# A change to a kernel

A Trainium2 kernel in Tile. Each change is traced through the code before it is run; then its result is given, and at the end why.

## The inputs

From the reference program:

~~~python
kernel_name = 'mk_prb_d2_jaxref_r8_587b2d'
~~~

The reference program's inputs, by name, type and shape:

~~~text
L0_attn_query: float32 [4, 1024, 128]
L0_attn_key: float32 [4, 256, 128]
L0_attn_value: float32 [4, 256, 128]
L0_attn_in_proj_weight: float32 [384, 128]
L0_attn_out_proj_weight: float32 [128, 128]
L0_ffn_w_gate: float32 [352, 128]
L0_ffn_w_up: float32 [352, 128]
L0_ffn_w_down: float32 [128, 352]
L1_attn_Wq: float32 [128, 128]
L1_attn_Wk: float32 [128, 128]
L1_attn_Wv: float32 [128, 128]
L1_attn_Wo: float32 [128, 128]
L1_attn_bo: float32 [128]
L1_attn_Wconv: float32 [128, 128, 3]
L1_ffn_gate_w: float32 [128, 8]
L1_ffn_bias: float32 [8]
L1_ffn_up_w: float32 [8, 128, 512]
L1_ffn_up_b: float32 [8, 512]
L1_ffn_down_w: float32 [8, 512, 128]
L1_ffn_down_b: float32 [8, 128]
L1_ffn_sw_up: float32 [128, 512]
L1_ffn_sb_up: float32 [512]
L1_ffn_sw_down: float32 [512, 128]
L1_ffn_sb_down: float32 [128]
~~~

## The kernel

This version passes the check below. Parts that the changes do not touch are left out, as marked.

~~~python
from contextlib import ExitStack
import concourse.bass as bass
import concourse.tile as tile
from concourse import mybir
from concourse._compat import with_exitstack
from concourse.masks import make_identity
F32 = mybir.dt.float32
I32 = mybir.dt.int32
BF = mybir.dt.bfloat16
AF = mybir.ActivationFunctionType
# ... lines 11 to 16 stand in the diff
class Stream:
    def __init__(self, gen, total):
        self.gen, self.total, self.done, self.live = gen, total, 0.0, True
    def step(self):
        try:
            self.done += next(self.gen) or 0.0
        except StopIteration:
            self.live = False
def weave(*streams):
    streams = [s for s in streams if s is not None]
    while True:
        live = [s for s in streams if s.live]
        if not live:
            return
        min(live, key=lambda s: s.done / s.total).step()
@with_exitstack
def block_kernel(ctx: ExitStack, tc: tile.TileContext, a: dict, out: bass.AP):
    nc = tc.nc
    x_in = a["L0_attn_query"]
    B, T, E = x_in.shape
    H = 16
    D = E // H
    G = 4
    NT = T // P
# ... lines 41 to 58 stand in the diff
    count = [0]
    def mk(pool, shape, dtype, tag):
        count[0] += 1
        return pool.tile(shape, dtype, tag=tag, name=f"{tag}_{count[0]}")
    def const(shape, dtype, tag):
        return mk(cp, shape, dtype, tag)
    def big():
        return mk(p_big, [P, 2, 512], F32, "big")
    def misc():
        return mk(p_misc, [P, 512], F32, "misc")
    ident = const([P, P], F32, "ident")
    make_identity(nc, ident)
    identb = const([P, P], BF, "identb")
    nc.vector.tensor_copy(identb, ident)
    def mask(tag, width, base, step, cm):
        m = const([P, width], BF, tag)
        nc.gpsimd.memset(m, 0.0)
        nc.gpsimd.affine_select(
            out=m, in_=m, pattern=[[step, width]], compare_op=ALU.is_ge,
            fill=NEG, base=base, channel_multiplier=cm,
        )
        return m
    m0_q = mask("m0_q", P, 0, -1, 1)
    m1_q = [mask(f"m1_q{r}", 48, r, -3, 1) for r in range(3)]
    eps_c = const([P, NT, 1], F32, "eps_c")
# ... lines 84 to 91 stand in the diff
    VW = D + 1
    vaugs = []
    for layer, nkt in ((0, NT), (1, -(-TK1 // P))):
        pair = []
        for i in range(2):
            v = const([P, nkt, H * VW + 32], F32, f"vaug{layer}{i}")
            nc.vector.memset(v, 0.0)
            nc.vector.memset(
                v[:, :, : H * VW].rearrange("p j (h r) -> p j h r", r=VW)[:, :, :, D : D + 1], 1.0
            )
            pair.append(v)
        vaugs.append(pair)
    NSQ, NSK = 4, 3
    sqs, sks = [], []
    for i in range(NSQ):
        t_ = const([P, G, 512], BF, f"sq{i}")
        nc.vector.memset(t_, 0.0)
        sqs.append(t_)
    for i in range(NSK):
        t_ = const([P, G, T], BF, f"sk{i}")
        nc.vector.memset(t_, 0.0)
        nc.vector.memset(t_[96:99], 1.0)
        sks.append(t_)
    def load_x(b):
        x = const([P, NT, E], F32, f"x{b}")
        nc.sync.dma_start(out=x, in_=x_in[b].rearrange("(t p) e -> p t e", p=P))
        return x
    xs = [load_x(b) for b in range(B)]
    nat_in = mk(ring, [P, 3, E], F32, "ring")
    nc.sync.dma_start(out=nat_in, in_=a["L0_attn_in_proj_weight"].rearrange("(s p) e -> p s e", p=P))
    nat_wg = mk(ring, [P, 3, E], F32, "ring")
    nat_wu = mk(ring, [P, 3, E], F32, "ring")
    for nat, src in ((nat_wg, a["L0_ffn_w_gate"]), (nat_wu, a["L0_ffn_w_up"])):
        nc.sync.dma_start(out=nat[:, 0:2, :], in_=src[0:256, :].rearrange("(s p) e -> p s e", p=P))
# ... lines 126 to 153 stand in the diff
        return ps[:cols, :rows]
    def plain_w(tag, src):
        w = const([P, E], F32, tag)
        nc.vector.tensor_copy(w, transposed(src, P, P))
        return w
    def quant(dst, src, npart, nb):
        sc = mk(w2, [P, nb], F32, "qsc")[:npart]
        rs = mk(w2, [P, nb], F32, "qrs")[:npart]
        m = mk(w1, [P, nb, 16], F32, "qm")[:npart]
        mi = m.bitcast(I32)
        nc.vector.tensor_reduce(sc, src, axis=AX.X, op=ALU.max, apply_absolute_value=True)
        nc.vector.tensor_scalar(sc, sc, 1.0 / 6.0, 1e-12, ALU.mult, ALU.max)
        nc.vector.reciprocal(rs, sc)
        nc.vector.tensor_scalar(rs, rs, 1.0 - 2.0**-22, None, ALU.mult)
        nc.vector.tensor_tensor(dst, src, rs.unsqueeze(2).to_broadcast([npart, nb, 16]), ALU.mult)
        nc.vector.tensor_scalar(
            mi, dst.bitcast(I32), 0x7F800000, 0x00400000, ALU.bitwise_and, ALU.bitwise_or
        )
        nc.vector.tensor_scalar(m, m, 1.5, None, ALU.max)
        nc.vector.scalar_tensor_tensor(dst, dst, 2.0**-22, m, ALU.mult, ALU.add)
        nc.vector.tensor_tensor(dst, dst, m, ALU.subtract)
        nc.vector.scalar_tensor_tensor(
            dst, dst, 2.0**22, sc.unsqueeze(2).to_broadcast([npart, nb, 16]), ALU.mult, ALU.mult
        )
    def blocks(ap):
        return ap.rearrange("p (n k) -> p n k", k=16)
# ... lines 180 to 182 left out
    wgu = [const([P, INTER], F32, "wg"), const([P, INTER], F32, "wu")]
    for w, nat in zip(wgu, (nat_wg, nat_wu)):
        r = INTER - 256
        full = blocks(nat[:, 0:2, :].rearrange("p s e -> p (s e)"))
        quant(full, full, P, 16)
        quant(blocks(nat[:r, 2, :]), blocks(nat[:r, 2, :]), r, 8)
        for s, (i0, n) in enumerate(ICH):
            nc.scalar.copy(w[:, i0 : i0 + n], transposed(nat[:n, s, :], n, P))
    wd = const([P, len(ICH), E], F32, "wd")
    quant(blocks(nat_wd), blocks(nat_wd), P, INTER // 16)
    for s, (i0, n) in enumerate(ICH):
        nc.scalar.copy(wd[:n, s, :], transposed(nat_wd[:, i0 : i0 + n], P, n))
    def load_nat(name):
        nat = mk(ring, [P, E], F32, "ring")
# ... lines 197 to 201 left out
    wv1 = plain_w("wv1", load_nat("L1_attn_Wv"))
    wo1 = plain_w("wo1", load_nat("L1_attn_Wo"))
    nat_conv = mk(ring, [P, E, 3], F32, "ring")
    nc.sync.dma_start(out=nat_conv, in_=a["L1_attn_Wconv"])
# ... lines 206 to 222 stand in the diff
            nc.vector.bn_aggr(mv[:, t, :], st[:, t, :])
        nc.gpsimd.tensor_tensor(rstd, mv[:, :, 1:2], eps_c, ALU.add)
        nc.gpsimd.tensor_tensor(rstd, rstd, mhalf, ALU.pow)
        for t in range(NT):
            nc.vector.tensor_scalar(
                xn[:, t, :], x[:, t, :], mv[:, t, 0:1], rstd[:, t, :], ALU.subtract, ALU.mult
            )
        return xn
    def transpose_tokens(dst, src):
        for q in range(NT // 4):
            ps = misc()
            for t in range(4):
# ... lines 235 to 248 stand in the diff
            self.tk = TK1 if layer else T
            self.vis = Causal1() if layer else Causal0()
            self.vaug = vaugs[layer][b % 2]
            self.sk = {}
            self.ons = None
        def project(self, wq, wk, wv, srcq, srck):
# ... lines 255 to 279 stand in the diff
                for s_, (j, kp) in enumerate(kts):
                    nc.tensor.matmul(
                        ps[:kp, s_ * P : (s_ + 1) * P], srck[:, j * P : j * P + kp], wv,
                        start=True, stop=True,
                    )
                for kp in (P, kts[-1][1]) if kts[-1][1] < P else (P,):
                    some = [(s_, j) for s_, (j, n) in enumerate(kts) if n == kp]
                    s0, j1, n = some[0][0], some[0][1], len(some)
                    nc.vector.tensor_copy(
                        self.vaug[:kp, j1 : j1 + n, : H * VW].rearrange(
                            "p j (h r) -> p j h r", r=VW
                        )[:, :, :, 0:D],
                        ps[:kp, s0 * P : (s0 + n) * P].rearrange("p (j h d) -> p j h d", h=H, d=D),
                    )
                yield 1
    class Causal0:
        def by_query(self, i):
            return (i + 1) * P, i * P, m0_q
        def by_key(self, c):
            for j in range(4 * c + 4):
                q0 = max(c * 512, j * P)
                yield j, P, q0, P if j >= 4 * c else 0, 0, -1
    class Causal1:
# ... lines 303 to 315 left out
    class Unit:
        def __init__(self, ph, g, c):
            self.ph, self.g, self.c = ph, g, c
        def load(self):
            ph, g, c = self.ph, self.g, self.c
# ... lines 321 to 344 left out
        def maxima(self):
            sq, sk, c = self.sq, self.sk, self.c
            neg = mk(w2, [P, G, 4], F32, "neg")
            for t in range(4):
                kc, k0, m = self.ph.vis.by_query(4 * c + t)
                nh = 4 if kc <= 256 else 2 if kc <= 512 else 1
                for h0 in range(0, G, nh):
# ... lines 352 to 358 left out
                    for hh in range(nh):
                        h = h0 + hh
                        lhs = sq[:96, h, t * P : (t + 1) * P]
                        for n0 in range(0, kc, 512):
                            n1 = min(n0 + 512, kc)
# ... lines 364 to 370 left out
                    nc.vector.tensor_reduce(
                        neg[:, h0 : h0 + nh, t : t + 1], pv_[:, :, :kc],
                        axis=AX.X, op=ALU.max, negate=True,
# ... lines 374 to 377 left out
            flat = neg.rearrange("p h t -> p (h t)")
# ... lines 379 to 391 left out
        def weighted(self):
            ph, g, c, sq, sk = self.ph, self.g, self.c, self.sq, self.sk
            pv = mk(p_pv, [P, 512], F32, "pv")
            keys = list(ph.vis.by_key(c))
            def front(key):
                j, kp, q0, w, base, cm = key
# ... lines 398 to 400 left out
                for h0 in range(0, G, nh):
# ... lines 402 to 405 left out
                    for hh in range(nh):
                        nc.tensor.matmul(
                            ps[:kp, hh, :n], sk[:, h0 + hh, j * P : j * P + kp],
                            sq[:, h0 + hh, q0 - c * 512 : 512], start=True, stop=True,
                        )
                    nc.scalar.activation(pr[:kp, :, :n], ps[:kp, :, :n], AF.Exp, scale=SCALE)
                    if w:
                        nc.gpsimd.affine_select(
                            out=pr[:kp, :, :w], in_=pr[:kp, :, :w], pattern=[[0, nh], [1, w]],
                            compare_op=ALU.is_ge, fill=0.0, base=base, channel_multiplier=cm,
                        )
                    out_ += [pr[:, hh, :] for hh in range(nh)]
                    yield nh * n
                queue.append((key, out_))
            def back(key, prs):
                j, kp, q0, w, base, cm = key
                n = (c + 1) * 512 - q0
                for h in range(G):
                    h9 = (g * G + h) * VW
                    nc.tensor.matmul(
                        pv[32 * h : 32 * h + 32, q0 - c * 512 : 512],
                        ph.vaug[:kp, j, h9 : h9 + 32], prs[h][:kp, :n],
# ... lines 428 to 430 left out
            for key in keys:
                yield from front(key)
                if len(queue) > 1:
                    back(*queue.pop(0))
            while queue:
                back(*queue.pop(0))
# ... lines 437 to 443 stand in the diff
                    ps[:, t * P : (t + 1) * P], osb[:, t * P : (t + 1) * P], ident
                )
            v = ps.rearrange("p (t h r) -> p t h r", r=32, h=G)
            rs = mk(w2, [P, 4, G, 1], F32, "rsum")
            nc.vector.reciprocal(rs, v[:, :, :, D : D + 1])
            nc.vector.tensor_tensor(
                ph.ons[:, 4 * c : 4 * c + 4, 4 * g : 4 * g + 4, :],
                v[:, :, :, 0:D], rs.to_broadcast([P, 4, G, D]), ALU.mult,
            )
            yield 0
            if g == G - 1:
                self.finish()
        def finish(self):
            ph, c = self.ph, self.c
            wo = wo1 if ph.layer else wo0
            x = xs[ph.b]
            ps = misc()
            for t in range(4):
                nc.tensor.transpose(
                    ps[:, t * P : (t + 1) * P],
                    ph.ons[:, 4 * c + t, :, :].rearrange("p h d -> p (h d)"), ident,
                )
            oT = mk(w2, [P, 512], F32, "osb")
            nc.scalar.copy(oT, ps)
            ps = misc()
            for t in range(4):
                nc.tensor.matmul(
                    ps[:, t * P : (t + 1) * P], oT[:, t * P : (t + 1) * P], wo, start=True, stop=True
                )
# ... lines 473 to 506 stand in the diff
            yield 1
            for t in (tp, tp + 1):
                ps = misc()
                hq = mk(w2, [P, len(ICH), P], F32, "hq")
                for s, (i0, n) in enumerate(ICH):
                    nc.tensor.transpose(ps[:n, s * P : (s + 1) * P], hh[:, t % 2, i0 : i0 + n], ident)
                full = INTER // P
                nc.scalar.copy(hq[:, :full, :], ps[:, : full * P].rearrange("p (s q) -> p s q", q=P))
                n = ICH[-1][1]
                nc.scalar.copy(hq[:n, full, :], ps[:n, full * P : (full + 1) * P])
                ps = misc()
                for s, (i0, n) in enumerate(ICH):
                    nc.tensor.matmul(
                        ps[:, :E], hq[:n, s, :], wd[:n, s, :], start=s == 0, stop=s == len(ICH) - 1
# ... lines 521 to 536 stand in the diff
        x3 = xnT[:, : 3 * n].rearrange("p (n r) -> p n r", r=3)
        for r in range(3):
            nc.tensor.matmul(ps[:, :n], wconv[:, r, :], x3[:, :, r], start=r == 0, stop=r == 2)
        nc.vector.tensor_copy(kt[:, 0:1], xnT[:, 0:1])
# ... lines 541 to 645 stand in the diff
    order = [ph0[0], ph0[1], ph1[0], ph0[2], ph1[1], ph0[3], ph1[2], ph1[3]]
    units = [Unit(ph, g, c) for ph in order for g in range(G) for c in range(NC)]
    N, LEAD, U = len(units), 2, G * NC
    where = {id(ph): i * U for i, ph in enumerate(order)}
# ... lines 650 to 673 stand in the diff
            best = None
            for s in main:
                if s.live and (best is None or s.done / s.total < best[0]):
                    best = (s.done / s.total, s)
            for n0, n1, s in side:
                if s.live:
                    f = s.done / s.total * (n1 - n0 + 1) - (n - n0)
                    if (f < 1.0 or n >= n1) and (best is None or f < best[0]):
                        best = (f, s)
# ... lines 683 to 692 stand in the diff
    import concourse.bacc as _bacc
    import concourse.tile as _tile
    from concourse import mybir as _mybir
    from concourse.bass_utils import run_bass_kernel_spmd as _run
    nc = _bacc.Bacc("TRN2", target_bir_lowering=False, num_devices=1)
    arrays, args = {}, {}
# ... lines 699 to 709 stand in the diff
        block_kernel(tc, args, out)
    r = _run(nc, [arrays], core_ids=[0])
    return r.results[0]["out_0_dram"]
~~~

## The check

Each version is built for the chip and then run in the instruction-level simulator with its race detector on. The run must end, and the outputs must be finite and agree with the reference within bounds. A version can fail by a data race, a semaphore race, a deadlock, NaN or inf, wrong values, a read of memory that it has not written, or a refusal by the build. The simulator fills memory that was never written with NaN and refuses most reads of bytes that still belong to an earlier tile. Tile gives a tile its slot at its first write; tiles of one tag take their slots in the order in which the code first writes them, while other ready work may be reordered; a deadlock over slots is found when the kernel is built.

## Change 1, to the kernel above

~~~diff
--- before.py
+++ after.py
@@ -11,6 +11,7 @@
 ALU = mybir.AluOpType
 AX = mybir.AxisListType
 PSUM = bass.MemoryType.PSUM
+AFTER = mybir.DependencyInfo(mybir.DependencyClass.Sync, mybir.DependencyReason.DATA)
 P = 128
 NEG = -1e30
 EPS = 1e-5
@@ -41,18 +42,26 @@
     NC = T // 512
     INTER = a["L0_ffn_w_gate"].shape[0]
     TK1 = (T - 3) // 3 + 2
-    NE = a["L1_ffn_up_w"].shape[0]
-    IE = a["L1_ffn_up_w"].shape[2]
+    NE = a["L1_ffn_gate_w"].shape[1]
+    IE = a["L1_ffn_sw_up"].shape[1]
     NI = IE // P
     ICH = [(i, min(P, INTER - i)) for i in range(0, INTER, P)]
     SCALE = float(D) ** -0.5
+    WROW = a["wall"].shape[1]
+    GROUPS = [(0, 1), (2, 3)]
+    ntiles = lambda nb: (2 * T * nb + NE * (P - 1)) // P
+    MAXT = max(ntiles(len(g_)) for g_ in GROUPS)
     cp = ctx.enter_context(tc.tile_pool(name="const", bufs=1))
     w1 = ctx.enter_context(tc.tile_pool(name="w1", bufs=1))
     w2 = ctx.enter_context(tc.tile_pool(name="w2", bufs=2))
     ring = ctx.enter_context(tc.tile_pool(name="ring", bufs=4))
-    wst = ctx.enter_context(tc.tile_pool(name="wst", bufs=B))
-    dram = ctx.enter_context(tc.tile_pool(name="dram", bufs=2, space=bass.MemoryType.DRAM))
-    dramw = ctx.enter_context(tc.tile_pool(name="dramw", bufs=B, space=bass.MemoryType.DRAM))
+    xk = ctx.enter_context(tc.tile_pool(name="xk", bufs=2))
+    spl = ctx.enter_context(tc.tile_pool(name="spl", bufs=6))
+    gp = ctx.enter_context(tc.tile_pool(name="gp", bufs=1))
+    wring = ctx.enter_context(tc.tile_pool(name="wring", bufs=5))
+    hring = ctx.enter_context(tc.tile_pool(name="hring", bufs=4))
+    dram = ctx.enter_context(tc.tile_pool(name="dram", bufs=3, space=bass.MemoryType.DRAM))
+    dram1 = ctx.enter_context(tc.tile_pool(name="dram1", bufs=1, space=bass.MemoryType.DRAM))
     p_big = ctx.enter_context(tc.tile_pool(name="p_big", bufs=3, space=PSUM))
     p_misc = ctx.enter_context(tc.tile_pool(name="p_misc", bufs=1, space=PSUM))
     p_pv = ctx.enter_context(tc.tile_pool(name="p_pv", bufs=1, space=PSUM))
@@ -84,8 +93,19 @@
     nc.gpsimd.memset(eps_c, EPS)
     mhalf = const([P, NT, 1], F32, "mhalf")
     nc.gpsimd.memset(mhalf, -0.5)
-    ones_row = const([1, P], F32, "ones_row")
-    nc.gpsimd.memset(ones_row, 1.0)
+    ones_b = const([P, P], BF, "ones_b")
+    nc.vector.memset(ones_b, 1.0)
+    below = const([P, P], BF, "below")
+    nc.gpsimd.affine_select(
+        out=below, in_=ones_b, pattern=[[1, P]], compare_op=ALU.is_gt,
+        fill=0.0, base=0, channel_multiplier=-1,
+    )
+    zrow = const([P, 1, P], F32, "zrow")
+    nc.vector.memset(zrow, 0.0)
+    iota_p = const([P, 1], F32, "iota_p")
+    nc.gpsimd.iota(iota_p, [[0, 1]], base=0, channel_multiplier=1, allow_small_or_imprecise_dtypes=True)
+    iota_j = const([P, MAXT], F32, "iota_j")
+    nc.gpsimd.iota(iota_j, [[1, MAXT]], base=0, channel_multiplier=0, allow_small_or_imprecise_dtypes=True)
     rev = const([P, NT, NE], F32, "rev")
     for e in range(NE):
         nc.gpsimd.memset(rev[:, :, e : e + 1], float(NE - e))
@@ -126,28 +146,18 @@
         nc.sync.dma_start(out=nat[: INTER - 256, 2, :], in_=src[256:INTER, :])
     nat_wd = mk(ring, [P, INTER], F32, "ring")
     nc.sync.dma_start(out=nat_wd, in_=a["L0_ffn_w_down"])
-    upw = const([P, NE + 1, IE], F32, "upw")
-    downw = const([P, NE + 1, NI, E], F32, "downw")
-    nc.gpsimd.dma_start(out=upw[:, NE, :], in_=a["L1_ffn_sw_up"])
-    nc.gpsimd.dma_start(out=downw[:, NE, :, :], in_=a["L1_ffn_sw_down"].rearrange("(c p) h -> p c h", p=P))
-    for e in range(0, NE, 4):
-        nc.gpsimd.dma_start(
-            out=upw[:, e : e + 4, :], in_=a["L1_ffn_up_w"][e : e + 4].rearrange("e h i -> h e i")
-        )
-    for e in range(0, NE, 4):
-        nc.gpsimd.dma_start(
-            out=downw[:, e : e + 4, :, :].rearrange("p e c h -> p (e c) h"),
-            in_=a["L1_ffn_down_w"][e : e + 4].rearrange("e (c p) h -> p (e c) h", p=P),
-        )
+    s_up = const([P, IE], F32, "s_up")
+    s_down = const([P, NI, E], F32, "s_down")
+    nc.gpsimd.dma_start(out=s_up, in_=a["L1_ffn_sw_up"])
+    nc.gpsimd.dma_start(out=s_down, in_=a["L1_ffn_sw_down"].rearrange("(c p) h -> p c h", p=P))
     gate_w = const([P, NE], F32, "gate_w")
     nc.sync.dma_start(out=gate_w, in_=a["L1_ffn_gate_w"])
-    gate_b = const([1, NE], F32, "gate_b")
-    nc.sync.dma_start(out=gate_b, in_=a["L1_ffn_bias"].unsqueeze(0))
+    gate_b = const([NE, 1], F32, "gate_b")
+    nc.sync.dma_start(out=gate_b, in_=a["L1_ffn_bias"].unsqueeze(1))
     bo_bc = const([P, E], F32, "bo_bc")
     nc.sync.dma_start(out=bo_bc, in_=a["L1_attn_bo"].unsqueeze(0).to_broadcast([P, E]))
-    db9 = const([NE + 1, E], F32, "db9")
-    nc.sync.dma_start(out=db9[0:NE, :], in_=a["L1_ffn_down_b"])
-    nc.sync.dma_start(out=db9[NE : NE + 1, :], in_=a["L1_ffn_sb_down"].unsqueeze(0))
+    sb_bc = const([P, E], F32, "sb_bc")
+    nc.sync.dma_start(out=sb_bc, in_=a["L1_ffn_sb_down"].unsqueeze(0).to_broadcast([P, E]))
     def transposed(src, rows, cols):
         ps = misc()
         nc.tensor.transpose(ps[:cols, :rows], src, ident[:rows, :rows])
@@ -206,17 +216,15 @@
     wconv = const([P, 3, E], F32, "wconv")
     for r in range(3):
         nc.vector.tensor_copy(wconv[:, r, :], transposed(nat_conv[:, :, r], P, P))
-    NB = (NE + 1) * NI
-    nat_ub = mk(ring, [NB, P], F32, "ring")
-    nc.sync.dma_start(out=nat_ub[0 : NE * NI, :], in_=a["L1_ffn_up_b"].rearrange("e (c p) -> (e c) p", p=P))
-    nc.sync.dma_start(out=nat_ub[NE * NI : NB, :], in_=a["L1_ffn_sb_up"].rearrange("(c p) -> c p", p=P))
-    upb = const([P, NB], F32, "upb")
-    nc.vector.tensor_copy(upb, transposed(nat_ub, NB, P))
-    def layernorm(x):
+    nat_ub = mk(ring, [NI, P], F32, "ring")
+    nc.sync.dma_start(out=nat_ub, in_=a["L1_ffn_sb_up"].rearrange("(c p) -> c p", p=P))
+    s_ub = const([P, NI], F32, "s_ub")
+    nc.vector.tensor_copy(s_ub, transposed(nat_ub, NI, P))
+    def layernorm(x, pool, tag):
         st = mk(w1, [P, NT, 6], F32, "lnst")
         mv = mk(w1, [P, NT, 2], F32, "lnmv")
         rstd = mk(w1, [P, NT, 1], F32, "lnrs")
-        xn = mk(w2, [P, NT, E], F32, "xn")
+        xn = mk(pool, [P, NT, E], F32, tag)
         for t in range(NT):
             nc.vector.bn_stats(st[:, t, :], x[:, t, :])
         for t in range(NT):
@@ -235,14 +243,15 @@
                 nc.tensor.transpose(ps[:, t * P : (t + 1) * P], src[:, 4 * q + t, :], ident)
             nc.scalar.copy(dst[:, q * 512 : (q + 1) * 512], ps)
             yield 1
-    def split3(ps, n, tag):
-        s = mk(w1, [P, 3, T], BF, tag)
-        r = mk(w1, [P, T], F32, "resid")
-        nc.scalar.copy(s[:, 0, :n], ps)
-        nc.vector.tensor_tensor(r[:, :n], ps, s[:, 0, :n], ALU.subtract)
-        nc.scalar.copy(s[:, 1, :n], r[:, :n])
-        nc.vector.tensor_tensor(s[:, 2, :n], r[:, :n], s[:, 1, :n], ALU.subtract)
-        return s
+    def split3(ps, n, dst, parts):
+        r = mk(w1, [P, 512], F32, "resid")[:, :n]
+        sp = [mk(spl, [P, 512], BF, "spl")[:, :n] for _ in range(3)]
+        nc.scalar.copy(sp[0], ps)
+        nc.vector.tensor_tensor(r, ps, sp[0], ALU.subtract)
+        nc.scalar.copy(sp[1], r)
+        nc.vector.tensor_tensor(sp[2], r, sp[1], ALU.subtract)
+        for i in range(parts):
+            nc.sync.dma_start(out=dst(i), in_=sp[i % 3])
     class Phase:
         def __init__(self, layer, b):
             self.layer, self.b = layer, b
@@ -255,25 +264,15 @@
             tk = self.tk
             self.drq = mk(dram, [H, 3, D, T], BF, "drq")
             self.drk = mk(dram, [H, 5, D, T], BF, "drk")
-            ps = big()
-            for c in range(NC):
-                nc.tensor.matmul(
-                    ps[:, c, :], wq, srcq[:, c * 512 : (c + 1) * 512], start=True, stop=True
-                )
-            s = split3(ps.rearrange("p c n -> p (c n)"), T, "qsplit")
-            for i in range(3):
-                nc.sync.dma_start(out=self.drq[:, i], in_=s[:, i, :])
-            yield 1
-            ps = big()
-            for c0 in range(0, tk, 512):
-                n = min(512, tk - c0)
-                nc.tensor.matmul(
-                    ps[:, c0 // 512, :n], wk, srck[:, c0 : c0 + n], start=True, stop=True
-                )
-            s = split3(ps.rearrange("p c n -> p (c n)")[:, :tk], tk, "ksplit")
-            for i in range(5):
-                nc.sync.dma_start(out=self.drk[:, i, :, :tk], in_=s[:, i % 3, :tk])
-            yield 1
+            for w, src, n_all, dr, parts in (
+                (wq, srcq, T, self.drq, 3), (wk, srck, tk, self.drk, 5)
+            ):
+                for c0 in range(0, n_all, 512):
+                    n = min(512, n_all - c0)
+                    ps = misc()
+                    nc.tensor.matmul(ps[:, :n], w, src[:, c0 : c0 + n], start=True, stop=True)
+                    split3(ps[:, :n], n, lambda i: dr[:, i, :, c0 : c0 + n], parts)
+                    yield 1
             for j0 in range(0, tk, 512):
                 ps = misc()
                 kts = [(j, min(P, tk - j * P)) for j in range(j0 // P, min(j0 // P + 4, -(-tk // P)))]
@@ -437,7 +436,7 @@
             osb = mk(w2, [P, 512], F32, "osb")
             nc.scalar.copy(osb, pv)
             if ph.ons is None:
-                ph.ons = mk(w2, [P, NT, H, D], F32, "on")
+                ph.ons = mk(w1, [P, NT, H, D], F32, "on")
             ps = misc()
             for t in range(4):
                 nc.tensor.transpose(
@@ -473,34 +472,33 @@
             xc = x[:, 4 * c : 4 * c + 4, :].rearrange("p t e -> p (t e)")
             nc.vector.tensor_tensor(xc, xc, ps, ALU.add)
     def before0(ph, state):
-        xn = layernorm(xs[ph.b])
+        xn = layernorm(xs[ph.b], w2, "xn")
         state["xn"] = xn
         yield 1
-        xnT = mk(w2, [P, T], F32, "xnT")
+        xnT = mk(w1, [P, T], F32, "xnT")
         yield from transpose_tokens(xnT, xn)
         yield from ph.project(wq0, wk0, wv0, xnT, xnT)
     def ffn0(b, state):
         x, xn = xs[b], state["xn"]
-        xq = mk(w1, [P, NT, E], F32, "xq")
         flat = blocks(xn.rearrange("p t e -> p (t e)"))
-        quant(blocks(xq.rearrange("p t e -> p (t e)")), flat, P, T // 16)
+        for i in range(2):
+            half = flat[:, i * T // 32 : (i + 1) * T // 32, :]
+            quant(half, half, P, T // 32)
         yield 1
-        xqT = mk(w2, [P, T], F32, "xnT")
-        yield from transpose_tokens(xqT, xq)
+        xqT = mk(w1, [P, T], F32, "xqT")
+        yield from transpose_tokens(xqT, xn)
         for tp in range(0, NT, 2):
-            hh = mk(w2, [P, 2, INTER], F32, "hh")
+            hh = mk(w1, [P, 2, INTER], F32, "hh")
             for t in (tp, tp + 1):
                 ps = big()
                 for s in range(2):
                     nc.tensor.matmul(
                         ps[:, s, :INTER], xqT[:, t * P : (t + 1) * P], wgu[s], start=True, stop=True
                     )
-                sg = mk(w2, [P, INTER], F32, "sg")
-                nc.scalar.activation(sg, ps[:, 0, :INTER], AF.Tanh, scale=0.5)
-                nc.vector.scalar_tensor_tensor(sg, sg, 1.0, ps[:, 0, :INTER], ALU.add, ALU.mult)
-                nc.vector.scalar_tensor_tensor(
-                    hh[:, t % 2, :], sg, 0.5, ps[:, 1, :INTER], ALU.mult, ALU.mult
-                )
+                h = hh[:, t % 2, :]
+                nc.scalar.activation(h, ps[:, 0, :INTER], AF.Tanh, scale=0.5)
+                nc.vector.scalar_tensor_tensor(h, h, 1.0, ps[:, 0, :INTER], ALU.add, ALU.mult)
+                nc.vector.scalar_tensor_tensor(h, h, 0.5, ps[:, 1, :INTER], ALU.mult, ALU.mult)
                 yield 1
             hb = blocks(hh.rearrange("p t i -> p (t i)"))
             quant(hb, hb, P, 2 * INTER // 16)
@@ -521,16 +519,15 @@
                     )
                 nc.vector.tensor_tensor(x[:, t, :], x[:, t, :], ps[:, :E], ALU.add)
                 yield 1
-    def before1(ph, state):
+    def before1(ph, state, grp):
         x = xs[ph.b]
-        xn = layernorm(x)
+        xn = layernorm(x, xk, "xn2")
+        state["xn2"] = xn
         nc.gpsimd.tensor_tensor(x, x, bo_bc.unsqueeze(1).to_broadcast([P, NT, E]), ALU.add)
         yield 1
-        xnT = mk(w2, [P, T], F32, "xnT")
+        xnT = mk(w1, [P, T], F32, "xn2T")
         yield from transpose_tokens(xnT, xn)
         state["xn2T"] = xnT
-        state["xd"] = mk(dramw, [P, T], F32, "xd")
-        nc.sync.dma_start(out=state["xd"], in_=xnT)
         kt = mk(w1, [P, TK1], F32, "ktmp")
         ps = misc()
         n = TK1 - 1
@@ -541,105 +538,248 @@
         nc.vector.tensor_copy(kt[:, 1:TK1], ps[:, :n])
         yield 1
         yield from ph.project(wq1, wk1, wv1, xnT, kt)
-        yield from routing(state)
-    def routing(state):
+        yield from grp.route(ph.b, xnT)
+    class Group:
+        def __init__(self, batches):
+            self.batches = batches
+            self.nt = nt = NT * len(batches)
+            self.tiles = ntiles(len(batches))
+            self.o = mk(gp, [P, 2, nt, NE], F32, "g_o")
+            self.w = mk(gp, [P, 2, nt, 1], F32, "g_w")
+            self.m = mk(gp, [P, nt + 1, NE], BF, "g_m")
+            nc.gpsimd.memset(self.m[:, nt, :], 0.0)
+            self.xs = mk(dram1, [self.tiles * P, E], F32, f"xs{batches[0]}")
+            self.ys = mk(dram1, [self.tiles * P, E], F32, f"ys{batches[0]}")
+            self.cleared = nc.gpsimd.dma_start(
+                out=self.xs.rearrange("(t p) e -> p t e", p=P),
+                in_=zrow.to_broadcast([P, self.tiles, E]),
+            )
+        def route(self, b, xnT):
+            t0 = NT * self.batches.index(b)
+            ps = misc()
+            for c in range(NC):
+                pg = big()[:NE, 0, :]
+                nc.tensor.matmul(
+                    pg, gate_w, xnT[:, c * 512 : (c + 1) * 512], start=True, stop=True
+                )
+                sT = mk(w1, [P, 512], F32, "resid")[:NE]
+                nc.scalar.activation(sT, pg, AF.Sigmoid, bias=gate_b)
+                for t in range(4):
+                    nc.tensor.transpose(
+                        ps[:, (4 * c + t) * NE : (4 * c + t + 1) * NE],
+                        sT[:, t * P : (t + 1) * P], ident[:NE, :NE],
+                    )
+            shape = [P, NT, NE]
+            s = mk(w1, shape, F32, "rt_s")
+            nc.vector.tensor_copy(s, ps[:, : NT * NE].rearrange("p (t e) -> p t e", e=NE))
+            yield 1
+            m1, m2 = (self.w[:, k, t0 : t0 + NT, :] for k in range(2))
+            o1, o2 = (self.o[:, k, t0 : t0 + NT, :] for k in range(2))
+            top = mk(w1, [P, NT, 1], F32, "rt_top")
+            s2 = mk(w1, shape, F32, "rt_s2")
+            def first_largest(dst, m, v):
+                nc.vector.tensor_reduce(m, v, axis=AX.X, op=ALU.max)
+                nc.vector.tensor_tensor(dst, v, m.to_broadcast(shape), ALU.is_equal)
+                nc.vector.tensor_tensor(dst, dst, rev, ALU.mult)
+                nc.vector.tensor_reduce(top, dst, axis=AX.X, op=ALU.max)
+                nc.vector.tensor_tensor(dst, dst, top.to_broadcast(shape), ALU.is_equal)
+            first_largest(o1, m1, s)
+            nc.vector.scalar_tensor_tensor(s2, o1, -4.0, s, ALU.mult, ALU.add)
+            first_largest(o2, m2, s2)
+            nc.vector.tensor_tensor(self.m[:, t0 : t0 + NT, :], o1, o2, ALU.add)
+            nc.vector.scalar_tensor_tensor(top, m1, 1e-6, m2, ALU.add, ALU.add)
+            nc.vector.reciprocal(top, top)
+            nc.vector.tensor_tensor(m1, m1, top, ALU.mult)
+            nc.vector.tensor_tensor(m2, m2, top, ALU.mult)
+            yield 1
+        def plan(self):
+            nt, nj = self.nt, self.tiles
+            ps = misc()[:, : (nt + 1) * NE].rearrange("p (t e) -> p t e", e=NE)
+            nc.tensor.matmul(ps, below, self.m, start=True, stop=False)
+            for t in range(nt):
+                nc.tensor.matmul(
+                    ps[:, t + 1 :, :], ones_b,
+                    self.m[:, t : t + 1, :].to_broadcast([P, nt - t, NE]),
+                    start=False, stop=t == nt - 1,
+                )
+            yield 1
+            ni = mk(w1, [P, NE], I32, "pl_ni")
+            nf = mk(w1, [P, NE], F32, "pl_nf")
+            en = mk(w1, [P, 1, NE], F32, "pl_en")
+            nc.vector.tensor_scalar(ni, ps[:, nt, :], float(P - 1), None, ALU.add)
+            nc.vector.tensor_scalar(ni, ni, 7, None, ALU.arith_shift_right)
+            nc.vector.tensor_copy(nf, ni)
+            nc.vector.tensor_copy(en[:, :, 0], nf[:, 0:1])
+            for e in range(1, NE):
+                nc.vector.tensor_tensor(en[:, :, e], en[:, :, e - 1], nf[:, e : e + 1], ALU.add)
+            st = mk(w1, [P, 1, NE], F32, "pl_st")
+            nc.vector.tensor_tensor(st[:, 0, :], en[:, 0, :], nf, ALU.subtract)
+            slot = mk(w1, [P, nt, NE], F32, "pl_slot")
+            nc.vector.scalar_tensor_tensor(
+                slot, st.to_broadcast([P, nt, NE]), float(P), ps[:, :nt, :], ALU.mult, ALU.add
+            )
+            self.rows = mk(gp, [P, 2, nt], I32, "g_rows")
+            row = mk(w1, [P, nt, 1], F32, "pl_row")
+            for k in range(2):
+                nc.vector.tensor_tensor(self.o[:, k], self.o[:, k], slot, ALU.mult)
+                nc.vector.tensor_reduce(row, self.o[:, k], axis=AX.X, op=ALU.add)
+                nc.vector.tensor_copy(self.rows[:, k, :], row[:, :, 0])
+            cmp = mk(w1, [P, MAXT, NE], F32, "ktmp")[:, :nj]
+            ex = mk(w1, [P, MAXT, 1], F32, "pl_ex")[:, :nj]
+            nc.vector.tensor_tensor(
+                cmp, iota_j[:, :nj].unsqueeze(2).to_broadcast([P, nj, NE]),
+                en.to_broadcast([P, nj, NE]), ALU.is_ge,
+            )
+            nc.vector.tensor_reduce(ex, cmp, axis=AX.X, op=ALU.add)
+            nc.vector.tensor_scalar(ex, ex, float(NE - 1), float(P), ALU.min, ALU.mult)
+            self.wrows = mk(gp, [P, MAXT], I32, "g_wrows")
+            nc.vector.tensor_scalar(self.wrows[:, :nj], ex[:, :, 0], iota_p, None, ALU.add)
+            yield 1
+        def scatter(self, states):
+            key = f"scatter{self.batches[0]}"
+            moves = []
+            for bi, b in enumerate(self.batches):
+                xn = states[b]["xn2"]
+                for t in range(NT):
+                    for k in range(2):
+                        i = bi * NT + t
+                        m = nc.gpsimd.indirect_dma_start(
+                            out=self.xs,
+                            out_offset=bass.IndirectOffsetOnAxis(
+                                ap=self.rows[:, k, i : i + 1], axis=0
+                            ),
+                            in_=xn[:, t, :], in_offset=None,
+                        )
+                        tc.declare_no_dep(m.ins, group=key, reason="distinct rows")
+                        tc.add_to_no_dep_group(key, m.ins)
+                        tc.add_manual_dep(m.ins, self.cleared.ins.name, AFTER, reason="cleared first")
+                        moves.append(m)
+                    if t % 4 == 3:
+                        yield 1
+            done = nc.gpsimd.memset(mk(gp, [P, 1], F32, "g_done"), 0.0)
+            for m in moves:
+                tc.add_manual_dep(done.ins, m.ins.name, AFTER, reason="all rows are there")
+            tc.declare_fence(done.ins, group=key)
+            self.scattered = done
+        def experts(self):
+            for j0 in range(0, self.tiles, 4):
+                nj = min(4, self.tiles - j0)
+                xg = mk(w2, [P, 4, E], F32, "xg")
+                ld = nc.sync.dma_start(
+                    out=xg[:, :nj, :],
+                    in_=self.xs[j0 * P : (j0 + nj) * P].rearrange("(t p) e -> p t e", p=P),
+                )
+                tc.add_manual_dep(ld.ins, self.scattered.ins.name, AFTER, reason="all rows are there")
+                ws = []
+                for j in range(j0, j0 + nj):
+                    w = mk(wring, [P, WROW], F32, "wexp")
+                    nc.gpsimd.indirect_dma_start(
+                        out=w, out_offset=None, in_=a["wall"],
+                        in_offset=bass.IndirectOffsetOnAxis(ap=self.wrows[:, j : j + 1], axis=0),
+                    )
+                    ws.append(w)
+                ps = misc()
+                for t in range(nj):
+                    nc.tensor.transpose(ps[:, t * P : (t + 1) * P], xg[:, t, :], ident)
+                xT = mk(w2, [P, 4, P], F32, "xgT")
+                nc.vector.tensor_copy(
+                    xT[:, :nj, :], ps[:, : nj * P].rearrange("p (t n) -> p t n", n=P)
+                )
+                yield 1
+                hs = []
+                for t0 in range(0, nj, 2):
+                    pu = big()
+                    for t in range(t0, min(t0 + 2, nj)):
+                        for c in range(NI):
+                            nc.tensor.matmul(
+                                pu[:, t - t0, c * P : (c + 1) * P],
+                                ws[t][:, c * P : (c + 1) * P], xT[:, t, :], start=True, stop=True,
+                            )
+                        h = mk(hring, [P, NI, P], F32, "hact")
+                        for c in range(NI):
+                            nc.scalar.activation(
+                                h[:, c, :], pu[:, t - t0, c * P : (c + 1) * P], AF.Gelu,
+                                bias=ws[t][:, 2 * IE + c : 2 * IE + c + 1],
+                            )
+                        hs.append(h)
+                ps = misc()
+                y = mk(w2, [P, 4, E], F32, "xg")
+                for t in range(nj):
+                    for c in range(NI):
+                        nc.tensor.matmul(
+                            ps[:, t * P : (t + 1) * P], hs[t][:, c, :],
+                            ws[t][:, IE + c * P : IE + (c + 1) * P],
+                            start=c == 0, stop=c == NI - 1,
+                        )
+                    nc.vector.tensor_tensor(
+                        y[:, t, :], ps[:, t * P : (t + 1) * P], ws[t][:, 2 * IE + NI :], ALU.add
+                    )
+                nc.sync.dma_start(
+                    out=self.ys[j0 * P : (j0 + nj) * P].rearrange("(t p) e -> p t e", p=P),
+                    in_=y[:, :nj, :],
+                )
+                yield 1
+        def combine(self, b, state):
+            x = xs[b]
+            acc = mk(w1, [P, NT, E], F32, "acc")
+            nc.sync.dma_start(out=acc, in_=state["acc"])
+            bi = self.batches.index(b)
+            for t in range(NT):
+                for k in range(2):
+                    yk = mk(w2, [P, E], F32, "yk")
+                    i = bi * NT + t
+                    nc.gpsimd.indirect_dma_start(
+                        out=yk, out_offset=None, in_=self.ys,
+                        in_offset=bass.IndirectOffsetOnAxis(ap=self.rows[:, k, i : i + 1], axis=0),
+                    )
+                    nc.vector.scalar_tensor_tensor(
+                        acc[:, t, :], yk, self.w[:, k, i, :], acc[:, t, :], ALU.mult, ALU.add
+                    )
+                if t % 2 == 1:
+                    yield 1
+            mx = mk(w1, [P, NT, 1], F32, "mx")
+            nc.vector.tensor_reduce(mx, acc, axis=AX.X, op=ALU.max, apply_absolute_value=True)
+            nc.vector.tensor_scalar(mx, mx, 0.1, 1e-6, ALU.mult, ALU.add)
+            nc.vector.reciprocal(mx, mx)
+            nc.vector.tensor_scalar(mx, mx, 0.1, None, ALU.mult)
+            for t in range(NT):
+                nc.vector.scalar_tensor_tensor(
+                    acc[:, t, :], acc[:, t, :], mx[:, t, :], x[:, t, :], ALU.mult, ALU.add
+                )
+            nc.sync.dma_start(out=out[b].rearrange("(t p) e -> p t e", p=P), in_=acc)
+            yield 1
+    def shared(state):
         xnT = state["xn2T"]
-        ps = misc()
-        for t in range(NT):
-            dst = ps[:, t * NE : (t + 1) * NE]
-            nc.tensor.matmul(dst, xnT[:, t * P : (t + 1) * P], gate_w, start=True, stop=False)
-            nc.tensor.matmul(dst, ones_row, gate_b, start=False, stop=True)
-        shape = [P, NT, NE]
-        s = mk(w1, shape, F32, "rt_s")
-        nc.scalar.activation(s, ps[:, : NT * NE].rearrange("p (t e) -> p t e", e=NE), AF.Sigmoid)
-        m1 = mk(w1, [P, NT, 1], F32, "rt_m1")
-        m2 = mk(w1, [P, NT, 1], F32, "rt_m2")
-        top = mk(w1, [P, NT, 1], F32, "rt_top")
-        o1 = mk(w1, shape, F32, "rt_o1")
-        o2 = mk(w1, shape, F32, "rt_o2")
-        s2 = mk(w1, shape, F32, "rt_s2")
-        def first_largest(dst, m, v):
-            nc.vector.tensor_reduce(m, v, axis=AX.X, op=ALU.max)
-            nc.vector.tensor_tensor(dst, v, m.to_broadcast(shape), ALU.is_equal)
-            nc.vector.tensor_tensor(dst, dst, rev, ALU.mult)
-            nc.vector.tensor_reduce(top, dst, axis=AX.X, op=ALU.max)
-            nc.vector.tensor_tensor(dst, dst, top.to_broadcast(shape), ALU.is_equal)
-        first_largest(o1, m1, s)
-        nc.vector.scalar_tensor_tensor(s2, o1, -4.0, s, ALU.mult, ALU.add)
-        first_largest(o2, m2, s2)
-        nc.vector.tensor_tensor(o1, o1, o2, ALU.add)
-        nc.vector.tensor_tensor(o1, o1, s, ALU.mult)
-        nc.vector.scalar_tensor_tensor(m1, m1, 1e-6, m2, ALU.add, ALU.add)
-        nc.vector.reciprocal(m1, m1)
-        w9 = mk(wst, [P, NT, NE + 1], F32, "w9")
-        nc.gpsimd.memset(w9[:, :, NE : NE + 1], 1.0)
-        nc.vector.tensor_tensor(w9[:, :, 0:NE], o1, m1.to_broadcast(shape), ALU.mult)
-        ps = big()
-        for t in range(NT):
-            nc.tensor.transpose(
-                ps[: NE + 1, t // 4, (t % 4) * P : (t % 4 + 1) * P], w9[:, t, :], ident
+        state["acc"] = mk(dram, [P, NT, E], F32, "acc")
+        for c2 in range(NC):
+            hs = []
+            for i0 in range(0, NI, 2):
+                ps = big()
+                for i in range(2):
+                    nc.tensor.matmul(
+                        ps[:, i, :], s_up[:, (i0 + i) * P : (i0 + i + 1) * P],
+                        xnT[:, c2 * 512 : (c2 + 1) * 512], start=True, stop=True,
+                    )
+                for i in range(2):
+                    h = mk(hring, [P, NI, P], F32, "hact").rearrange("p c n -> p (c n)")
+                    nc.scalar.activation(
+                        h, ps[:, i, :], AF.Gelu, bias=s_ub[:, i0 + i : i0 + i + 1]
+                    )
+                    hs.append(h)
+            ps = misc()
+            for t in range(4):
+                for i in range(NI):
+                    nc.tensor.matmul(
+                        ps[:, t * P : (t + 1) * P], hs[i][:, t * P : (t + 1) * P],
+                        s_down[:, i, :], start=i == 0, stop=i == NI - 1,
+                    )
+            acc = mk(w2, [P, 4, E], F32, "xg")
+            nc.vector.tensor_tensor(
+                acc, ps.rearrange("p (t e) -> p t e", e=E),
+                sb_bc.unsqueeze(1).to_broadcast([P, 4, E]), ALU.add,
             )
-        w9T = mk(w1, [P, T], F32, "resid")[: NE + 1]
-        nc.vector.tensor_copy(w9T, ps[: NE + 1].rearrange("p c n -> p (c n)"))
-        drw = mk(dramw, [NE + 1, T], F32, "drw")
-        nc.sync.dma_start(out=drw, in_=w9T)
-        state["w9"], state["w9T"] = w9, drw
-        yield 1
-    def experts(b, state):
-        x, w9 = xs[b], state["w9"]
-        xnT = mk(w2, [P, T], F32, "xnT")
-        nc.sync.dma_start(out=xnT, in_=state["xd"])
-        w9T = mk(w1, [P, T], F32, "resid")[: NE + 1]
-        nc.sync.dma_start(out=w9T, in_=state["w9T"])
-        acc = mk(w2, [P, NT, E], F32, "xn")
-        for e in [NE, *range(NE)]:
-            hs = []
-            for ic in range(NI):
-                ps = big()
-                for c in range(NC):
-                    nc.tensor.matmul(
-                        ps[:, c, :], upw[:, e, ic * P : (ic + 1) * P],
-                        xnT[:, c * 512 : (c + 1) * 512], start=True, stop=True,
-                    )
-                h = mk(ring, [P, T], F32, "ring")
-                col = e * NI + ic
-                nc.scalar.activation(
-                    h, ps.rearrange("p c n -> p (c n)"), AF.Gelu, bias=upb[:, col : col + 1]
-                )
-                hs.append(h)
-                yield 1
-            ps = big()
-            po = ps.rearrange("p c (t e) -> p (c t) e", e=E)
-            for t in range(NT):
-                for ic in range(NI):
-                    nc.tensor.matmul(
-                        po[:, t, :], hs[ic][:, t * P : (t + 1) * P], downw[:, e, ic, :],
-                        start=ic == 0, stop=ic == NI - 1 and e < NE,
-                    )
-                if e == NE:
-                    nc.tensor.matmul(
-                        po[:, t, :], w9T[:, t * P : (t + 1) * P], db9, start=False, stop=True
-                    )
-                if t % 4 == 3:
-                    yield 1
-            if e == NE:
-                nc.vector.tensor_copy(acc, po)
-            else:
-                for t in range(NT):
-                    nc.vector.scalar_tensor_tensor(
-                        acc[:, t, :], po[:, t, :], w9[:, t, e : e + 1], acc[:, t, :], ALU.mult, ALU.add
-                    )
+            nc.sync.dma_start(out=state["acc"][:, 4 * c2 : 4 * c2 + 4, :], in_=acc)
             yield 1
-        mx = mk(w1, [P, NT, 1], F32, "mx")
-        nc.vector.tensor_reduce(mx, acc, axis=AX.X, op=ALU.max, apply_absolute_value=True)
-        nc.vector.tensor_scalar(mx, mx, 0.1, 1e-6, ALU.mult, ALU.add)
-        nc.vector.reciprocal(mx, mx)
-        nc.vector.tensor_scalar(mx, mx, 0.1, None, ALU.mult)
-        for t in range(NT):
-            nc.vector.scalar_tensor_tensor(
-                acc[:, t, :], acc[:, t, :], mx[:, t, :], x[:, t, :], ALU.mult, ALU.add
-            )
-        nc.sync.dma_start(out=out[b].rearrange("(t p) e -> p t e", p=P), in_=acc)
     st0, st1 = [{} for _ in range(B)], [{} for _ in range(B)]
     ph0 = [Phase(0, b) for b in range(B)]
     ph1 = [Phase(1, b) for b in range(B)]
@@ -650,24 +790,51 @@
     fillers = []
     def filler(n0, n1, gen, total):
         fillers.append((n0, n1, Stream(gen, float(total))))
+    groups = []
     for b in range(1, B):
         w = where[id(ph0[b])]
-        filler(max(0, w - 7), w - 2, before0(ph0[b], st0[b]), 7)
+        filler(max(0, w - 7), w - 2, before0(ph0[b], st0[b]), 9)
     for b in range(B):
         w = where[id(ph0[b])]
         filler(w, w + 7, ffn0(b, st0[b]), 23)
-        w = where[id(ph1[b])]
-        filler(w - 6 if b < 3 else w - 6, w - 2, before1(ph1[b], st1[b]), 10)
+    def group_of(b):
+        for g_ in groups:
+            if b in g_.batches:
+                return g_
+        groups.append(Group(next(bs for bs in GROUPS if b in bs)))
+        return groups[-1]
+    def block1(b):
+        yield from before1(ph1[b], st1[b], group_of(b))
+        yield from shared(st1[b])
+    def plan(bs):
+        grp = group_of(bs[0])
+        yield from grp.plan()
+        yield from grp.scatter(st1)
+    def experts(bs):
+        yield from group_of(bs[0]).experts()
+    def combine(b):
+        yield from group_of(b).combine(b, st1[b])
+    for b in range(B):
+        w0 = where[id(ph0[b])] + 10
+        filler(w0, min(where[id(ph1[b])] - 2, w0 + 5), block1(b), 12)
+    filler(25, 26, plan((0, 1)), 6)
+    filler(27, 45, experts((0, 1)), 20)
+    filler(46, 47, combine(0), 5)
+    filler(48, 49, combine(1), 5)
+    filler(55, 55, plan((2, 3)), 6)
+    filler(56, 65, experts((2, 3)), 20)
+    filler(66, 66, combine(2), 5)
+    filler(67, 67, combine(3), 5)
     for _ in before0(ph0[0], st0[0]):
         pass
     units[0].load()
-    for n in range(N + LEAD):
+    for n in range(N + LEAD + 2):
         if n + 1 < N:
             units[n + 1].load()
         main = []
         if n < N:
             main.append(Stream(units[n].maxima(), units[n].max_total()))
-        if n >= LEAD:
+        if LEAD <= n < N + LEAD:
             main.append(Stream(units[n - LEAD].weighted(), units[n - LEAD].exp_total()))
         side = [f for f in fillers if f[0] <= n and f[2].live]
         while True:
@@ -683,10 +850,10 @@
             if best is None:
                 break
             best[1].step()
-    for b in range(B):
-        for _ in experts(b, st1[b]):
-            pass
+    for n0, n1, s in fillers:
+        assert not s.live and s.done == s.total, (n0, n1, s.done, s.total)
 _UNUSED = ("L0_attn_key", "L0_attn_value")
+_STACKED = ("L1_ffn_up_w", "L1_ffn_down_w", "L1_ffn_up_b", "L1_ffn_down_b")
 _OUT = ((4, 1024, 128), "float32")
 def kernel(**inputs):
     import numpy as _np
@@ -699,11 +866,28 @@
     for name, v in inputs.items():
         if name in _UNUSED:
             continue
+        if name in _STACKED:
+            continue
         v = _np.ascontiguousarray(v)
         arrays[f"in_{name}_dram"] = v
         args[name] = nc.dram_tensor(
             f"in_{name}_dram", v.shape, _mybir.dt.from_np(v.dtype), kind="ExternalInput"
         ).ap()
+    uw, dw, ub, db = (_np.asarray(inputs[n]) for n in _STACKED)
+    ne, h, i = uw.shape
+    wall = _np.concatenate(
+        [
+            uw.reshape(ne, h, 128, i // 128).transpose(0, 1, 3, 2).reshape(ne * 128, i),
+            dw.reshape(ne * 128, i // 128 * h),
+            ub.reshape(ne * 128, i // 128),
+            _np.repeat(db, 128, axis=0),
+        ],
+        axis=1,
+    )
+    arrays["in_wall_dram"] = wall
+    args["wall"] = nc.dram_tensor(
+        "in_wall_dram", wall.shape, _mybir.dt.from_np(wall.dtype), kind="ExternalInput"
+    ).ap()
     shape, dtype = _OUT
     out = nc.dram_tensor("out_0_dram", shape, _mybir.dt.from_np(_np.dtype(dtype)), kind="ExternalOutput").ap()
     with _tile.TileContext(nc) as tc:
~~~

### Trace

1. Hunks in order.
- `AFTER`: a Sync dependency constant.
- Sizes and pools: `GROUPS`, `ntiles`, `MAXT`; pools xk, spl, gp, wring, hring, dram (3), dram1.
- Constants: `ones_b`, `below`, `zrow`, `iota_p`, `iota_j`.
- Weights: stacked expert tiles removed; `s_up`, `s_down`, `sb_bc`, `gate_b` as [NE,1].
- `split3`/`project`: chunks of 512 through `misc`, "spl" and "resid".
- `on`, `xnT`, `xqT`, `hh` move to w1; quant runs in place on `xn`.
- `Group`: route, plan, scatter, experts, combine; also `shared`.
- Filler schedule, loop to N+LEAD+2, and the host array `wall`.

2. Sizes. B=4, T=1024, E=128, so NT=8 and NC=2. `shared` writes a 512-wide activation into "hact" [P,NI,P] flattened, which needs NI=4, IE=512. Taking NE=8 as the example: ntiles(2) = (4096+1016)//128 = 39. The padded count, the sum of ceil(n_e/128), is at most 39, so rows end at 4991 in a 4992-row tile. This closes for any NE, because the formula is that bound.

3. `wall` layout. Up column c·128+p holds hidden p·4+c after the transpose. Row p of `dw.reshape(ne*128, ...)` holds hidden 4p..4p+3, so block c in lane p is hidden 4p+c. `ub.reshape(ne*128, 4)` agrees. The widths are 512+512+4+128=1156, and the kernel reads `2 * IE + c` for the bias and `2 * IE + NI :` for the last 128. Permutation and offsets agree.

4. `project`. T yields chunks 0 and 512; TK1=342 yields one chunk of 342. The lambda over `c0`, `n`, `dr` is called before the loop moves. Every `misc` bank is read before the yield. Six spl slots serve two calls. The live "drq" tiles at n=34–39 are ph1[1] (loaded through n=38), ph0[3] and ph1[2], exactly three. At n=18–23 they are ph1[0], ph0[2] and ph1[1]. Closed.

5. Schedule. U=8; ph0 starts at 0, 8, 24, 40 and ph1 at 16, 32, 48, 56. block1 runs 10–14, 18–23, 34–39, 50–54. A phase's last weighted unit falls at start+9, so `finish` for ph0[0] is traced at n=9, before block1(0) at 10. ph1[3] loads at n=55, after 54. finish(ph1[3]) is at 65 and combine(3) at 67; the loop reaches 67. A filler with `n >= n1` remains eligible until it is dead, so deadlines hold.

6. Yield totals against the assert. before0: 1+2+4+2=9. block1: 1+2+1+(2+1+1)+2+2=12. plan plus scatter: 2+4=6. experts: ten groups of two =20. combine: 4+1=5. All equal the declared totals. The code after the last yield of scatter runs in the step that ends the generator, before experts starts at 27.

7. Routing. `pg` is [8,512], sigmoid bias [8,1] on the same partitions, then eight transposes into one misc tile, copied to `s` before the yield. `m1·1/(m1+1e-6+m2)` equals the old weight. `m` holds 0 or 1, exact in BF16.

8. Plan arithmetic. `below` keeps j>p, so as lhsT it gives an exclusive prefix over lanes. The first matmul has start=True over all (16+1)·8=136 columns; column block 16 is zero from `memset(self.m[:, nt, :], 0.0)`. Trip t=0 adds tile 0's totals to blocks 1..16; t=8 adds to 9..16; t=15 to 16 alone. By the Trainium skill's PSUM page the first flag clears the bits and later matmuls without it accumulate where bits are set, and the last flag changes nothing. Block 16 is the total. `(n+127)>>7` gives tile counts; `en` is their running sum, and counting `j >= en[e]` gives the expert, clipped to 7. `wrows` ≤ 1023, inside the 1024 rows of `wall`.

9. Does plan's misc tile, kept across `yield 1` with one slot, deadlock? Another stream may trace a misc write between. That write waits for the plan's reads: `tensor_scalar(ni, ps[:, nt, :]...` and the `slot` instruction. These need only pl_* tiles, used nowhere but in plan, and the plan's matmuls. Nothing behind the blocked misc tile feeds them, so they can be scheduled first. No cycle.

10. Does gp with bufs=1 trap group 2? Group (2,3) starts at n=34. Group 1's `g_m` and `g_o` are last used by n=26. `g_w`, however, is read by combine until n=49, while route(2) first writes it, through `m1`, near n=38. That write must wait for combine(1). Combine needs `acc`, `ys`, `rows` and `x`; experts(0,1) needs misc, big, xg, hact and wexp. Route(2) has already copied misc to `s`, and the tiles it keeps are its own rt_* and group 2's g_*, none of them used by experts(0,1), combine(0) or combine(1). No cycle; this costs time only.

11. Other rings. hact: 4 slots, up to 4 live, never held over a yield. wexp: 5 slots, 4 live, next four traced after their last reads. xn2: two slots, batches 0 and 1 scattered by 26, batch 2 written from 34. DRAM "acc": the fourth, from block1(3) at n=50 or later, comes after combine(0), traced at 46–47. `on` with one slot: phases are sequential, and finish precedes the next first write. vaug parity reuse is at least eight units behind the readers.

12. Scatter ordering. Each move carries `AFTER` on `self.cleared`; the rows are distinct by the prefix sum. The memset `done` depends on every move, and each `ld` on `scattered`. The DMA page demands the completion wait between dependent DMAs; Sync edges supply that, assuming the first argument is the later instruction, as the reasons state. All padded rows were cleared to zero, so no NaN reaches the experts. `ys` is wholly written, ten stores covering 39 tiles, before the gathers, whose dependency is left to ordinary tracking. How `declare_no_dep` works internally is not printed.

13. Operand legality. GpSimd touches only SBUF and DRAM. VectorE instructions have at most one PSUM input: `slot` takes `ps` plus SBUF `st`; `y` takes `ps` plus SBUF. Matmul outputs are at most 512 wide. In-place quant on `xn` follows the transposes of before0. The removed upw and downw, with nine 2 KiB slices each, free about 36 KiB, against wring's 23 KiB and hring's 8 KiB; growth elsewhere is not summed here.

14. Weighing. No certain fault was met. The riskiest access is the unordered group of scatters into `self.xs`, closed by distinct rows and by `tc.add_manual_dep(ld.ins, self.scattered.ins.name, AFTER, ...)`. Next comes group 2's wait for `g_w`, closed by combine needing nothing behind it. The forecast is that the version passes, with residual doubt in the builder's no-dependency group.

Verdict before the run: it passes the check (chance of passing: 77 in 100).

### Result

The version passed the check.

## Why change 1 passed

A near version deadlocked:

~~~text
DeadlockException: Deadlock detected!
Tile g_m_1729_7670 (needed by I-7671, InstMemset from kernel.py::549) is waiting for a slot of tag 'g_m' of pool 'gp' (bufs=1); all of that tag's slots are held by g_m_596_2510.
Tile xnT_741_3115 (needed by I-3116, InstActivation from kernel.py::564) is waiting for a slot of tag 'xnT' of pool 'w2' (bufs=2); all of that tag's slots are held by xnT_503_2114, xnT_610_2580.
If the tiles on a line above must be live at the same time, raise bufs= for their tag or give some of them another tag.
  line 880, in kernel: with _tile.TileContext(nc) as tc:
~~~

From that version to this one (the hunks that bear on the fault; 8 others are left out):

~~~diff
--- before.py
+++ after.py
@@ -475,5 +476,5 @@
         state["xn"] = xn
         yield 1
-        xnT = mk(w2, [P, T], F32, "xnT")
+        xnT = mk(w1, [P, T], F32, "xnT")
         yield from transpose_tokens(xnT, xn)
         yield from ph.project(wq0, wk0, wv0, xnT, xnT)
@@ -485,5 +486,5 @@
             quant(half, half, P, T // 32)
         yield 1
-        xqT = mk(w2, [P, T], F32, "xnT")
+        xqT = mk(w1, [P, T], F32, "xqT")
         yield from transpose_tokens(xqT, xn)
         for tp in range(0, NT, 2):
@@ -525,5 +526,5 @@
         nc.gpsimd.tensor_tensor(x, x, bo_bc.unsqueeze(1).to_broadcast([P, NT, E]), ALU.add)
         yield 1
-        xnT = mk(w2, [P, T], F32, "xnT")
+        xnT = mk(w1, [P, T], F32, "xn2T")
         yield from transpose_tokens(xnT, xn)
         state["xn2T"] = xnT
@@ -556,18 +557,17 @@
         def route(self, b, xnT):
             t0 = NT * self.batches.index(b)
-            ps = big()
+            ps = misc()
             for c in range(NC):
+                pg = big()[:NE, 0, :]
                 nc.tensor.matmul(
-                    ps[:NE, c, :], gate_w, xnT[:, c * 512 : (c + 1) * 512], start=True, stop=True
-                )
-            sT = mk(w2, [P, T], F32, "xnT")[:NE]
-            nc.scalar.activation(
-                sT, ps[:NE].rearrange("p c n -> p (c n)"), AF.Sigmoid, bias=gate_b
-            )
-            ps = misc()
-            for t in range(NT):
-                nc.tensor.transpose(
-                    ps[:, t * NE : (t + 1) * NE], sT[:, t * P : (t + 1) * P], ident[:NE, :NE]
-                )
+                    pg, gate_w, xnT[:, c * 512 : (c + 1) * 512], start=True, stop=True
+                )
+                sT = mk(w1, [P, 512], F32, "resid")[:NE]
+                nc.scalar.activation(sT, pg, AF.Sigmoid, bias=gate_b)
+                for t in range(4):
+                    nc.tensor.transpose(
+                        ps[:, (4 * c + t) * NE : (4 * c + t + 1) * NE],
+                        sT[:, t * P : (t + 1) * P], ident[:NE, :NE],
+                    )
             shape = [P, NT, NE]
             s = mk(w1, shape, F32, "rt_s")
~~~

The tightest place is the set of transposed-token tiles. `before1` keeps its tile in `state["xn2T"]` until `shared` has read it, and `route` runs in between. Meanwhile `ffn0` of another batch can hold its own transposed tile across yields.

In the near version all of these, and `sT` in `route`, shared tag `xnT` of `w2` with two slots. The message names `xnT_741_3115`, needed by an activation (the one that writes `sT`), waiting on `xnT_503_2114` and `xnT_610_2580`. The holders are likely the `xqT` of `ffn0` for batch 1 and the `xn2T` of batch 0. `shared`, the last reader of the second, is traced after `sT`. Both holders' remaining work needs `misc` tiles, which have one slot and are first written in code order, behind `route`'s transposes of `sT`. So `sT` waited on tiles that waited on it. The `g_m` line is likely downstream: its old tile waits for `plan`.

This version uses separate tags `xnT`, `xqT` and `xn2T` in `w1`, and `sT = mk(w1, [P, 512], F32, "resid")[:NE]`. An earlier `resid` tile's readers all sit inside `split3` or an earlier `sT` chunk, traced before. The deciding rule is the stated slot rule, first writes in code order per tag.

On a chip. No chip run of this version is shown, and a pass in the simulator leaves that open.

The trace in hindsight. The forecast was right. The risk that broke the near version was not examined: step 11 lists hact, wexp, xn2, acc, on and vaug, but not `xnT`, `xqT`, `xn2T` or `resid`. Steps 9 and 10 came nearest, testing slot waits across streams: plan's `misc` tile and `g_w` held until combine(1). The pass settles both, and shows that the `g_m` wait resolves when `plan` can run. Step 12 rested on how `declare_no_dep` and the argument order of `add_manual_dep` work; the simulator accepted the result, while their internals stay unprinted. Recounts agree: 39 tiles, width 1156, yields 9, 12, 6, 20 and 5, and the last trip n=67.

To carry over. When several generators are woven together and share a slot tag, check for a tile held over yields whose last reader is traced after a new first write of that tag; count the holders against bufs, and check whether their remaining readers queue behind the waiter on another single-slot tag.
